# A change to a kernel

A Trainium2 kernel in raw Bass. Each change is traced through the code before it is run; then its result is given, and at the end why.

## The inputs

From the reference program:

~~~python
kernel_name = 'mk_seq_preln_d1_jaxref_r4_16c52b'
_drawn_inputs = setup_inputs
def setup_inputs(seed: int=0):
    np.random.seed(seed)
    _w = jnp.asarray
    def _L0_attn_setup():
        import jax, jax.numpy as jnp
        import numpy as np
        B, N, D = (2, 512, 256)
        H, DH = (16, 64)
        SOFTCLAMP = 50.0
        SCALE = DH ** (-0.5)
        key = jax.random.key(seed)
        ks = jax.random.split(key, 5)
        std = D ** (-0.5)
        return {'x': jax.random.normal(ks[0], (B, N, D), dtype=jnp.float32), 'Wq': jax.random.normal(ks[1], (H * DH, D), dtype=jnp.float32) * std, 'Wk': jax.random.normal(ks[2], (H * DH, D), dtype=jnp.float32) * std, 'Wv': jax.random.normal(ks[3], (H * DH, D), dtype=jnp.float32) * std, 'Wo': jax.random.normal(ks[4], (D, H * DH), dtype=jnp.float32) * std}
    _L0_attn_in = _L0_attn_setup()
    def _L0_ffn_setup():
        import jax, jax.numpy as jnp
        import numpy as np
        D, FF, E, K = (256, 256, 8, 2)
        B, S = (4, 256)
        def _gelu(x):
            return jax.nn.gelu(x, approximate=False)
        key = jax.random.key(seed)
        ks = jax.random.split(key, 12)
        s = 0.02
        return {'x': jax.random.normal(ks[0], (B, S, D), jnp.float32), 'gate_w': jax.random.normal(ks[1], (D, E), jnp.float32) * s, 'gate_b': jnp.zeros((E,), jnp.float32), 'sw1': jax.random.normal(ks[2], (D, FF), jnp.float32) * s, 'sb1': jnp.zeros((FF,), jnp.float32), 'sw2': jax.random.normal(ks[3], (FF, D), jnp.float32) * s, 'sb2': jnp.zeros((D,), jnp.float32), 'w1': jax.random.normal(ks[4], (E, D, FF), jnp.float32) * s, 'b1': jnp.zeros((E, FF), jnp.float32), 'w2': jax.random.normal(ks[5], (E, FF, D), jnp.float32) * s, 'b2': jnp.zeros((E, D), jnp.float32)}
    _L0_ffn_in = _L0_ffn_setup()
    _d = {'L0_attn_x': _L0_attn_in['x'], 'L0_attn_Wq': _L0_attn_in['Wq'], 'L0_attn_Wk': _L0_attn_in['Wk'], 'L0_attn_Wv': _L0_attn_in['Wv'], 'L0_attn_Wo': _L0_attn_in['Wo'], 'L0_ffn_gate_w': _L0_ffn_in['gate_w'], 'L0_ffn_gate_b': _L0_ffn_in['gate_b'], 'L0_ffn_sw1': _L0_ffn_in['sw1'], 'L0_ffn_sb1': _L0_ffn_in['sb1'], 'L0_ffn_sw2': _L0_ffn_in['sw2'], 'L0_ffn_sb2': _L0_ffn_in['sb2'], 'L0_ffn_w1': _L0_ffn_in['w1'], 'L0_ffn_b1': _L0_ffn_in['b1'], 'L0_ffn_w2': _L0_ffn_in['w2'], 'L0_ffn_b2': _L0_ffn_in['b2']}
    _x0 = _d['L0_attn_x']
    _d['L0_attn_x'] = jax.random.normal(jax.random.fold_in(jax.random.key(seed), 1), (16, 512, 256), dtype=_x0.dtype)
    del _x0
    return _d
def setup_inputs(seed=0):
    import zlib
    import numpy as np
    out = dict(_drawn_inputs(seed))
    spreads = {'L0_ffn_gate_b': (0.0, 0.521),
     'L0_ffn_sb1': (0.0, 0.536),
     'L0_ffn_sb2': (0.0, 0.1),
     'L0_ffn_b1': (0.0, 0.8),
     'L0_ffn_b2': (0.0, 0.332)}
    factors = {'L0_ffn_w1': 4.301, 'L0_ffn_w2': 4.011}
    for name, (base, spread) in spreads.items():
        noise = np.random.default_rng([zlib.crc32(name.encode()), seed]).standard_normal(out[name].shape)
        drawn = base * np.exp(spread * noise) if base else spread * noise
        out[name] = jnp.asarray(drawn.astype(out[name].dtype))
    for name, factor in factors.items():
        out[name] = (out[name] * factor).astype(out[name].dtype)
    return out
~~~

## The kernel

This version passes the check below. Parts that the changes do not touch are left out, as marked.

~~~python
from contextlib import ExitStack
import concourse.bass as bass
from concourse import mybir
F32 = mybir.dt.float32
F32R = mybir.dt.float32r
I32 = mybir.dt.int32
ALU = mybir.AluOpType
ACT = mybir.ActivationFunctionType
AX = mybir.AxisListType
P = 128
D = 256
DC = D // P
NSEQ, N = 16, 512
NT = N // P
H, DH = 16, 64
PAIRS = H // 2
HD = H * DH
FF = 256
FC = FF // P
E = 8
NE = E + 1
SOFTCLAMP = 50.0
SCALE = DH ** -0.5
# ... lines 24 to 53 stand in the diff
def block_program(nc, x, wqT, wkT, wvT, woT, gate_w, gate_b_rows, w1s, w1, w2s, w2,
                  b1_cols, b2_twice, sb2_cols, out):
    with ExitStack() as ctx:
        def sb(name, shape, dt=F32, stack=ctx):
            return stack.enter_context(nc.sbuf_tensor(name, shape, dt))
        def ps(name, shape):
# ... lines 60 to 76 stand in the diff
        x_next = sb("x_next", [P, NT, D])
        x_res = sb("x_res", [P, NT, D])
        xnT = [sb(f"xnT{s}", [P, DC, N], F32R) for s in ("h", "l")]
        qkT = [sb(f"qkT{s}", [P, 2, N], F32R) for s in ("h", "l")]
        x2T = qkT
# ... lines 82 to 88 left out
        logit = sb("logit", [P, NT, E])
        row1 = sb("row1", [P, NT, 1])
# ... lines 91 to 95 left out
            prob1 = sb("prob1", [P, 2, N], F32, arena)
# ... lines 97 to 100 left out
        with ExitStack() as arena:
            attnT = sb("attnT", [P, DC, N], F32, arena)
        with ExitStack() as arena:
            hT = [[sb(f"hT{k}{s}", [P, FC, N], F32R, arena) for s in ("h", "l")] for k in range(2)]
# ... lines 105 to 115 stand in the diff
            sb("under_compare", [P, 4 * N], F32, arena)
            greater = sb("greater", [P, NT, E, E], F32, arena)
            equal = sb("equal", [P, NT, E, E], F32, arena)
        def prob(p, u):
            return (prob0[p % 2], prob1, prob2)[u]
        ring = [ps(f"ring{k}", [P, 2, N]) for k in range(2)]
        acc = ps("acc", [P, 2, N])
# ... lines 123 to 131 stand in the diff
        stored = sem("stored")
        ring_full = sem("ring_full")
        act_emptied = sem("act_emptied")
        dve_emptied = sem("dve_emptied")
        turn_hi = sem("turn_hi")
        exp_done = sem("exp_done")
        masked = sem("masked")
        sum_steps = sem("sum_steps")
        den_done = sem("den_done")
        o_steps = sem("o_steps")
# ... lines 142 to 147 stand in the diff
        gate_steps = sem("gate_steps")
        gate_exp = sem("gate_exp")
        turned_gate = sem("turned_gate")
        combine_ready = sem("combine_ready")
        spread = sem("spread")
        h_steps = sem("h_steps")
        y_done = sem("y_done")
        acc_done = sem("acc_done")
# ... lines 156 to 204 stand in the diff
                sp.wait_ge(xnext_loaded, 16)
                sp.wait_ge(out_ready, i + 1)
                sp.dma_start(x_res[:, :, :], x_tiles[i]).then_inc(xres_loaded, 16)
                sp.wait_ge(out_ready, i + 2)
                sp.dma_start(out_tiles[i], x_next[:, :, :]).then_inc(stored, 16)
                stores = sp.to_reg(i * 16 + 16)
                sp.wait_ge(xnext_loaded, 16)
                sp.wait_ge(stored, stores)
        @block.gpsimd
        def _(pool):
# ... lines 215 to 217 left out
            nc.gpsimd.memset(pick_f[:, :, :], 0.0).then_inc(const_ready, 1)
            pool.wait_ge(const_ready, 1)
# ... lines 220 to 223 left out
            nc.gpsimd.affine_select(out=pick_f[:, :, :], in_=pick_f[:, :, :], compare_op=ALU.not_equal,
                                    fill=1.0, base=0, pattern=[[-1, E], [0, P]],
                                    channel_multiplier=1).then_inc(const_ready, 1)
            pool.wait_ge(const_ready, 2)
# ... lines 228 to 233 stand in the diff
                        exps = pool.to_reg(i * 24 + (3 * p + u + 1))
                        pool.wait_ge(const_ready, 3)
                        pool.wait_ge(exp_done, exps)
                        for _, at in SCORE_UNITS[u]:
                            diag = prob(p, u)[:, :, at:at + P]
                            last = nc.gpsimd.affine_select(out=diag, in_=diag, compare_op=ALU.is_ge, fill=0.0,
                                                           base=0, pattern=[[0, 2], [1, P]],
                                                           channel_multiplier=-1)
                        last.then_inc(masked, 1)
# ... lines 243 to 246 left out
                    nc.gpsimd.tensor_tensor(key_sum[:, :, :], t0[:, :, P:N], t13[:, :, 0:N - P],
                                            ALU.add).then_inc(sum_steps, 1)
                    pool.wait_ge(sum_steps, i * 24 + 3 * p + 1)
                    nc.gpsimd.tensor_tensor(key_sum[:, :, P:], key_sum[:, :, P:], t2[:, :, :],
                                            ALU.add).then_inc(sum_steps, 1)
                    pool.wait_ge(sum_steps, i * 24 + 3 * p + 2)
                    nc.gpsimd.tensor_tensor(key_sum[:, :, 2 * P:], key_sum[:, :, 2 * P:], t13[:, :, N - P:],
# ... lines 254 to 272 stand in the diff
                def exponentiate(n):
                    _, p, u = RING[n]
                    cols = prob(p, u)[:, :, :]
                    act.wait_ge(act_emptied, i * ACT_TURN + (ACT_FIRST + emptied(n)[0]))
                    nc.scalar.activation(cols, cols, ACT.Exp, scale=SOFTCLAMP).then_inc(exp_done, 1)
                waiting = None
                for n, (kind, a, b) in enumerate(RING):
                    slot = ring[n % 2]
                    if kind == "scores":
                        p, u = a, b
                        act.wait_ge(ring_full, full(n))
                        nc.scalar.activation(prob(p, u)[:, :, :], slot[:, :, 0:UNIT_COLS[u]],
                                             ACT.Tanh, scale=SCALE / SOFTCLAMP).then_inc(act_emptied, 1)
                        if waiting is not None:
                            exponentiate(waiting)
                        waiting = n
                    elif waiting is not None:
                        exponentiate(waiting)
# ... lines 291 to 300 stand in the diff
                        e = a
                        act.wait_ge(ring_full, full(n))
                        if e >= 1:
                            act.wait_ge(h_steps, i * 26 + (3 * e - 1))
                        for c in range(FC):
                            last = nc.scalar.activation(gelu[:, c, :], slot[:, c, :], ACT.Gelu,
                                                        bias=b1c[:, e, c:c + 1])
                        last.then_inc(act_emptied, 1)
                act.wait_ge(acc_done, i * 2 + 1)
                nc.scalar.activation(yT[:, 0, :], acc[:, 0, :], ACT.Identity,
                                     bias=sb2c[:, 0:1]).then_inc(y_copied, 1)
# ... lines 312 to 319 stand in the diff
                    last = nc.vector.bn_stats(stats[:, t, :], src[:, t, :])
                last.then_inc(ln_steps, 1)
                stats_done = dve.to_reg(steps + 1)
                dve.wait_ge(xnext_loaded, 16)
                dve.wait_ge(ln_steps, stats_done)
                for t in range(NT):
                    last = nc.vector.bn_aggr(mean_var[:, t, :], stats[:, t, :])
                last.then_inc(ln_steps, 1)
# ... lines 328 to 332 left out
                nc.vector.tensor_scalar(rstd[:, :, :].bitcast(I32), var_eps[:, :, :].bitcast(I32), -0.5,
                                        RSQRT_GUESS, ALU.mult, ALU.add).then_inc(ln_steps, 1)
                for k in range(NEWTON):
# ... lines 336 to 342 left out
                    nc.vector.scalar_tensor_tensor(rstd[:, :, :], newton[:, :, :], 1.5, rstd[:, :, :],
                                                   ALU.add, ALU.mult).then_inc(ln_steps, 1)
            def layernorm_apply(src, steps):
                dve.wait_ge(ln_steps, steps + LN_STEPS)
                for t in range(NT):
# ... lines 348 to 385 stand in the diff
                    dve.wait_ge(o_steps, i * 32 + (4 * p + 1))
                    nc.vector.tensor_tensor(norm[:, :], bank_o[:, :], norm[:, :], ALU.mult).then_inc(o_steps, 1)
                    dve.wait_ge(o_steps, i * 32 + (4 * p + 2))
                    if p >= 1:
                        dve.wait_ge(projected, i * PAIRS + p)
                    nc.vector.tensor_copy(oT[0][:, :], norm[:, :]).then_inc(o_steps, 1)
                    dve.wait_ge(o_steps, i * 32 + (4 * p + 3))
                    nc.vector.tensor_tensor(oT[1][:, :], norm[:, :], oT[0][:, :].bitcast(F32),
                                            ALU.subtract).then_inc(o_steps, 1)
# ... lines 395 to 408 stand in the diff
                normalise(PAIRS - 1)
                dve.wait_ge(projected, i * PAIRS + PAIRS)
                nc.vector.tensor_copy(attnT[:, 1, :], acc[:, 1, :]).then_inc(attn_copied, 1)
                dve.wait_ge(turned_attn, i + 1)
                dve.wait_ge(xres_loaded, i * 16 + 16)
                for k, bank in enumerate((bank_o, bank_d)):
                    half = x_res[:, 2 * k:2 * k + 2, :].rearrange("p t d -> p (t d)")
                    last = nc.vector.tensor_tensor(half, half, bank[:, :], ALU.add)
                last.then_inc(x1_ready, 1)
# ... lines 418 to 438 stand in the diff
                then(nc.vector.reciprocal(row1[:, :, :], row1[:, :, :]))
                then(nc.vector.tensor_tensor(prob8[:, :, :], logit[:, :, :],
                                             row1[:, :, :].to_broadcast([P, NT, E]), ALU.mult))
                shape = [P, NT, E, E]
# ... lines 443 to 451 left out
                then(nc.vector.scalar_tensor_tensor(combine[:, :, :], combine[:, :, :], 2.0, prob8[:, :, :],
                                                    ALU.is_lt, ALU.mult))
                then(nc.vector.tensor_copy(combine2[:, :, 0:E], combine[:, :, :]))
# ... lines 455 to 465 stand in the diff
                        nc.vector.tensor_tensor(gelu[:, :, :], gelu[:, :, :],
                                                bank[:, None, :].to_broadcast([P, FC, N]),
# ... lines 468 to 472 left out
                    nc.vector.tensor_copy(hh[:, :, :], gelu[:, :, :]).then_inc(h_steps, 1)
                    dve.wait_ge(h_steps, i * 26 + (3 * e + 1))
# ... lines 475 to 481 stand in the diff
                dve.wait_ge(turned_y, i + 1)
                for k, bank in enumerate((bank_o, bank_d)):
                    half = slice(2 * k, 2 * k + 2)
                    last = nc.vector.tensor_tensor(x_next[:, half, :].rearrange("p t d -> p (t d)"),
                                                   x_res[:, half, :].rearrange("p t d -> p (t d)"),
                                                   bank[:, :], ALU.add)
                last.then_inc(out_ready, 1)
        @block.tensor
        def _(pe):
            def product(dst, w, m, start, stop):
# ... lines 492 to 509 stand in the diff
                        last = product(slot[:, k, :], [a[:, c, t * P:(t + 1) * P] for a in xnT],
                                       [w[:, c, k * N:(k + 1) * N] for w in w_v], c == 0, c == DC - 1)
                last.then_inc(ring_full, 1)
            pe.wait_ge(const_ready, 3)
            pe.wait_ge(xn_ready, 1)
            turn_tokens(ring[0], x_next)
            pe.wait_ge(lo_split, 1)
            pe.wait_ge(dve_emptied, 1)
            for t in range(NT):
                if t >= 2:
                    pe.wait_ge(act_emptied, t - 1)
                project_v(ring[(t + 1) % 2], t)
# ... lines 522 to 528 stand in the diff
                    return i * ACT_TURN + (ACT_FIRST + k)
                def dves(k):
                    return i * DVE_TURN + (DVE_FIRST + k)
                turn = [0]
                def slot_for(*unit):
                    n = turn[0]
                    assert RING[n] == unit
                    turn[0] += 1
                    if n == 0:
                        pe.wait_ge(act_emptied, acts(0))
                    elif n == 1:
                        pe.wait_ge(dve_emptied, dves(0))
                    elif RING[n - 2][0] in EMPTIED_BY_ACT:
                        pe.wait_ge(act_emptied, acts(emptied(n - 2)[0]))
                    else:
                        pe.wait_ge(dve_emptied, dves(emptied(n - 2)[1]))
                    return ring[n % 2]
                def scores(p, u):
                    slot = slot_for("scores", p, u)
                    if u == 0:
                        n = RING.index(("qk", p, 0)) if p else -1
                        pe.wait_ge(dve_emptied, dves(emptied(n)[1] if p else 0))
                    for j, at in SCORE_UNITS[u]:
                        q = slice(j * P, N)
                        for n, (a, b) in enumerate(((0, 0), (0, 1), (1, 0))):
                            for h in range(2):
                                r = slice(h * DH, (h + 1) * DH)
                                last = pe.matmul(slot[:, h, at:at + N - j * P],
                                                 qkT[a][r, 1, j * P:(j + 1) * P], qkT[b][r, 0, q],
                                                 start=(n == 0), stop=(n == 2))
                    last.then_inc(ring_full, 1)
                def values(p):
                    if p == 0:
                        pe.wait_ge(out_ready, i + 1)
                    else:
                        pe.wait_ge(o_steps, i * 32 + (4 * p - 2))
                    units = [(u, j, at) for u in range(3) for j, at in SCORE_UNITS[u]]
                    for k, (u, j, at) in enumerate(units):
                        pe.wait_ge(masked, i * 24 + (3 * p + u + 1))
                        for h in range(2):
                            f = p * P + h * DH
                            pe.matmul(bank_o[h * DH:(h + 1) * DH, j * P:N], v[:, j, f:f + DH],
                                      prob(p, u)[:, h, at:at + N - j * P],
                                      start=(k == 0), stop=(k == len(units) - 1))
                def denominators(p):
                    pe.wait_ge(sum_steps, i * 24 + (3 * p + 3))
                    for h in range(2):
                        pe.matmul(bank_d[h * DH:(h + 1) * DH, 0:P], ones[:, :],
                                  prob(p, 0)[:, h, 0:P], start=True, stop=True)
                    for h in range(2):
                        last = pe.matmul(bank_d[h * DH:(h + 1) * DH, P:N], ones[:, :], key_sum[:, h, :],
                                         start=True, stop=True)
                    last.then_inc(den_done, 1)
                def project_out(p):
                    pe.wait_ge(o_steps, i * 32 + (4 * p + 4))
                    for c in range(DC):
                        last = product(acc[:, c, :], [w[:, p, c * P:(c + 1) * P] for w in w_o],
                                       [a[:, :] for a in oT], p == 0, p == PAIRS - 1)
                    last.then_inc(projected, 1)
                def turn_back(src, done):
                    for t in range(NT):
                        bank = (bank_o, bank_d)[t // 2]
                        for c in range(DC):
                            at = (t % 2) * D + c * P
                            last = pe.transpose(bank[:, at:at + P], src[:, c, t * P:(t + 1) * P], ident[:, :])
# ... lines 594 to 636 stand in the diff
                    for f in range(FC):
                        for c in range(DC):
                            last = product(slot[:, f, :], [w[:, e, c, f * P:(f + 1) * P] for w in w_1],
                                           [a[:, c, :] for a in x2T], c == 0, c == DC - 1)
                    last.then_inc(ring_full, 1)
# ... lines 642 to 647 left out
                def expert_out(e):
                    pe.wait_ge(h_steps, i * 26 + (3 * e + 2))
                    for c in range(DC):
                        for f in range(FC):
                            last = product(acc[:, c, :], [w[:, e, f, c * P:(c + 1) * P] for w in w_2],
                                           [a[:, f, :] for a in hT[e % 2]], e == 0 and f == 0,
                                           e == NE - 1 and f == FC - 1)
                        if e == NE - 1:
                            last.then_inc(acc_done, 1)
# ... lines 657 to 672 stand in the diff
                                  stop=False)
                for e in range(1, NE):
                    if e + 2 < NE:
# ... lines 676 to 682 stand in the diff
                turn_back(yT, turned_y)
                assert turn[0] == len(RING)
_OUT = "out_dram"
def kernel(L0_attn_x, L0_attn_Wq, L0_attn_Wk, L0_attn_Wv, L0_attn_Wo, L0_ffn_gate_w, L0_ffn_gate_b,
# ... lines 687 to 690 left out
    def laid(a):
        return np.ascontiguousarray(a)
    b1 = np.concatenate([np.asarray(L0_ffn_sb1)[None], np.asarray(L0_ffn_b1)])
    arrays = {
        "x": laid(L0_attn_x),
        "wqT": laid(np.asarray(L0_attn_Wq).T),
        "wkT": laid(np.asarray(L0_attn_Wk).T),
# ... lines 698 to 704 stand in the diff
        "w2": laid(L0_ffn_w2),
        "b1_cols": laid(b1.reshape(NE, FC, P).transpose(2, 0, 1)),
# ... lines 707 to 716 left out
~~~

## The check

Each version is built for the chip and then run in the instruction-level simulator with its race detector on. The run must end, and the outputs must be finite and agree with the reference within bounds. A version can fail by a data race, a semaphore race, a deadlock, NaN or inf, wrong values, a read of memory that it has not written, or a refusal by the build. The simulator fills memory that was never written with NaN and refuses most reads of bytes that still belong to an earlier tile.

## Change 1, to the kernel above

~~~diff
--- before.py
+++ after.py
@@ -24,30 +24,34 @@
 EPS = 1e-5
 RSQRT_GUESS = float(0x5F3759DF)
 NEWTON = 3
-STAGES = 2
 LN_STEPS = 4 + 3 * NEWTON
 SCORE_UNITS = [[(0, 0)], [(1, 0), (3, N - P)], [(2, 0)]]
 UNIT_COLS = [N, N, N // 2]
 def ring_plan():
     units = []
     for p in range(PAIRS):
-        units += [("scores", p, u) for u in range(3)]
         if p + 1 < PAIRS:
-            units.append(("qk", p + 1, 0))
+            units += [("scores", p, 0), ("scores", p, 1), ("scores", p, 2), ("qk", p + 1, 0)]
         else:
-            units.append(("turn1", 0, 0))
+            units += [("scores", p, 0), ("turn1", 0, 0), ("scores", p, 1), ("scores", p, 2)]
     units += [("v", t, 0) for t in range(NT)]
     units += [("turn2", 0, 0), ("gate", 0, 0)]
     units += [("hidden", e, 0) for e in range(NE)]
     units += [("qk", 0, 0)]
     return units
 RING = ring_plan()
+TURN2 = RING.index(("turn2", 0, 0))
 EMPTIED_BY_ACT = ("scores", "v", "hidden")
 ACT_FIRST, DVE_FIRST = NT, 2
 RING_FIRST = ACT_FIRST + DVE_FIRST
 ACT_TURN = sum(k[0] in EMPTIED_BY_ACT for k in RING)
 DVE_TURN = len(RING) - ACT_TURN
 assert len(RING) % 2 == 0 and RING_FIRST % 2 == 0
+HI_PARTS = {"turn1": 1, "qk": 2}
+HI_FIRST = sum(HI_PARTS.values())
+HI_TURN = sum(HI_PARTS.get(k[0], 0) for k in RING)
+def hi_parts(n):
+    return sum(HI_PARTS.get(k[0], 0) for k in RING[:n])
 def emptied(n):
     by_act = sum(k[0] in EMPTIED_BY_ACT for k in RING[:n + 1])
     return by_act, n + 1 - by_act
@@ -60,17 +64,25 @@
             return ctx.enter_context(nc.psum_tensor(name, shape, F32))
         def sem(name):
             return ctx.enter_context(nc.semaphore(name))
-        w_qk = [sb(f"w_qk{s}", [P, 2, DC, HD], F32R) for s in ("h", "l")]
-        w_v = [sb(f"w_v{s}", [P, DC, HD], F32R) for s in ("h", "l")]
-        w_o = [sb(f"w_o{s}", [P, PAIRS, D], F32R) for s in ("h", "l")]
-        w_1 = [sb(f"w_1{s}", [P, NE, DC, FF], F32R) for s in ("h", "l")]
-        w_2 = [sb(f"w_2{s}", [P, NE, FC, D], F32R) for s in ("h", "l")]
-        w_g = [sb(f"w_g{s}", [P, DC, E], F32R) for s in ("h", "l")]
+        GATE = DC * E
+        sizes = {"w_qk": 2 * DC * HD, "w_v": DC * HD, "w_o": PAIRS * D, "w_1": GATE + NE * DC * FF,
+                 "w_2": NE * FC * D}
+        split = {name: [sb(f"{name}h", [P, n], F32R)] for name, n in sizes.items()}
+        with ExitStack() as loads:
+            raw = {name: sb(f"{name}_raw", [P, n], F32, loads) for name, n in sizes.items()}
+        for name, n in sizes.items():
+            split[name].append(sb(f"{name}l", [P, n], F32R))
+        w_qk = [w[:, :].rearrange("p (m c f) -> p m c f", m=2, c=DC) for w in split["w_qk"]]
+        w_v = [w[:, :].rearrange("p (c f) -> p c f", c=DC) for w in split["w_v"]]
+        w_o = [w[:, :].rearrange("p (k d) -> p k d", k=PAIRS) for w in split["w_o"]]
+        w_g = [w[:, 0:GATE + P] for w in split["w_1"]]
+        w_1 = [w[:, GATE:].rearrange("p (e c f) -> p e c f", e=NE, c=DC) for w in split["w_1"]]
+        w_2 = [w[:, :].rearrange("p (e c d) -> p e c d", e=NE, c=FC) for w in split["w_2"]]
         b_2 = [sb(f"b_2{s}", [2 * E, D], F32R) for s in ("h", "l")]
         pick = sb("pick", [2 * E, E, P], F32R)
         b1c = sb("b1c", [P, NE, FC])
         sb2c = sb("sb2c", [P, DC])
-        gate_b = sb("gate_b", [P, E])
+        gate_b = sb("gate_b", [E, 1])
         ident = sb("ident", [P, P])
         ones = sb("ones", [P, DH])
         lower = sb("lower", [P, E, E])
@@ -105,11 +117,12 @@
             gelu = sb("gelu", [P, FC, N], F32, arena)
             combineT = sb("combineT", [2 * E, N], F32R, arena)
         with ExitStack() as arena:
+            sb("under_gateT", [P, 5 * FC * N], F32, arena)
+            gateT = sb("gateT", [E, N], F32, arena)
+        with ExitStack() as arena:
             sb("under_yT", [P, 4 * N], F32, arena)
             yT = sb("yT", [P, DC, N], F32, arena)
         with ExitStack() as arena:
-            stage = [sb(f"stage{k}", [P, 2048], F32, arena) for k in range(STAGES)]
-            small = sb("small", [P, DC * E], F32, arena)
             small2 = sb("small2", [2 * E, D], F32, arena)
             pick_f = sb("pick_f", [2 * E, E, P], F32, arena)
         with ExitStack() as arena:
@@ -123,9 +136,10 @@
         bank_o = ps("bank_o", [P, N])
         bank_d = ps("bank_d", [P, N])
         small_loaded = sem("small_loaded")
-        stage_loaded = [sem(f"stage_loaded{k}") for k in range(STAGES)]
         hi_split = sem("hi_split")
         lo_split = sem("lo_split")
+        expert_hi = sem("expert_hi")
+        expert_lo = sem("expert_lo")
         const_ready = sem("const_ready")
         xnext_loaded = sem("xnext_loaded")
         xres_loaded = sem("xres_loaded")
@@ -142,6 +156,10 @@
         projected = sem("projected")
         attn_copied = sem("attn_copied")
         turned_attn = sem("turned_attn")
+        turned2 = sem("turned2")
+        x2_hi = sem("x2_hi")
+        k_projected = sem("k_projected")
+        turned_logits = sem("turned_logits")
         x1_ready = sem("x1_ready")
         ln_steps = sem("ln_steps")
         xn_ready = sem("xn_ready")
@@ -156,49 +174,40 @@
         y_copied = sem("y_copied")
         turned_y = sem("turned_y")
         out_ready = sem("out_ready")
-        pieces = [
-            ([(wvT.rearrange("(c p) f -> p c f", p=P), 0, 2048)], [w[:, :] for w in w_v], (DC, HD)),
-            ([(wqT.rearrange("(c p) f -> p c f", p=P), 0, 2048)], [w[:, 0] for w in w_qk], (DC, HD)),
-            ([(wkT.rearrange("(c p) f -> p c f", p=P), 0, 2048)], [w[:, 1] for w in w_qk], (DC, HD)),
-            ([(woT.rearrange("(k p) d -> p k d", p=P), 0, 2048)], [w[:, :] for w in w_o], (PAIRS, D)),
+        def rows(a):
+            return a.rearrange("(c p) f -> p c f", p=P)
+        def cols(name, a, b, src):
+            return raw[name][:, a:b].rearrange("p (a b) -> p a b", b=src.shape[2]), src
+        one = DC * FF
+        loads = [
+            cols("w_v", 0, DC * HD, rows(wvT)),
+            cols("w_qk", 0, DC * HD, rows(wqT)),
+            cols("w_qk", DC * HD, 2 * DC * HD, rows(wkT)),
+            cols("w_o", 0, PAIRS * D, rows(woT)),
+            cols("w_1", 0, GATE, rows(gate_w)),
+            cols("w_1", GATE, GATE + one, rows(w1s)),
+            cols("w_1", GATE + one, GATE + NE * one, w1.rearrange("e (c p) f -> p (e c) f", p=P)),
+            cols("w_2", 0, one, rows(w2s)),
+            cols("w_2", one, NE * one, w2.rearrange("e (c p) f -> p (e c) f", p=P)),
         ]
-        for shared, routed, dst in ((w1s, w1, w_1), (w2s, w2, w_2)):
-            one = DC * FF
-            pieces.append((
-                [(shared.rearrange("(c p) f -> p c f", p=P), 0, one),
-                 (routed[0:2].rearrange("e (c p) f -> p (e c) f", p=P), one, 3 * one)],
-                [w[:, 0:3].rearrange("p e c f -> p (e c) f") for w in dst], (3 * DC, FF)))
-            for e0 in (2, 5):
-                pieces.append((
-                    [(routed[e0:e0 + 3].rearrange("e (c p) f -> p (e c) f", p=P), 0, 3 * one)],
-                    [w[:, e0 + 1:e0 + 4].rearrange("p e c f -> p (e c) f") for w in dst], (3 * DC, FF)))
-        NPIECES = len(pieces)
-        NPARTS = [0] * STAGES
-        piece_loaded = []
-        for k, (srcs, _, _) in enumerate(pieces):
-            NPARTS[k % STAGES] += len(srcs)
-            piece_loaded.append(16 * NPARTS[k % STAGES])
-        def staged(k):
-            (a, b) = pieces[k][2]
-            return stage[k % STAGES][:, 0:a * b].rearrange("p (a b) -> p a b", a=a)
+        loaded = [sem(f"loaded{k}") for k in range(len(loads))]
+        attention_parts = [("w_v", 0, DC * HD, 0), ("w_qk", 0, DC * HD, 1),
+                           ("w_qk", DC * HD, 2 * DC * HD, 2), ("w_o", 0, PAIRS * D, 3)]
+        expert_parts = [("w_1", 0, GATE + one, 5), ("w_1", GATE + one, GATE + NE * one, 6),
+                        ("w_2", 0, one, 7), ("w_2", one, NE * one, 8)]
         x_tiles = x.rearrange("s (t p) d -> s p t d", p=P)
         out_tiles = out.rearrange("s (t p) d -> s p t d", p=P)
         block = ctx.enter_context(nc.Block())
         @block.sync
         def _(sp):
             sp.dma_start(x_next[:, :, :], x_tiles[0]).then_inc(xnext_loaded, 16)
-            for k, (srcs, _, _) in enumerate(pieces):
+            for k, (dst, src) in enumerate(loads):
+                sp.dma_start(dst, src).then_inc(loaded[k], 16)
                 if k == 3:
-                    sp.dma_start(small[:, :], gate_w.rearrange("(c p) e -> p c e", p=P)).then_inc(small_loaded, 16)
                     sp.dma_start(small2[:, :], b2_twice).then_inc(small_loaded, 16)
                     sp.dma_start(b1c[:, :, :], b1_cols).then_inc(small_loaded, 16)
                     sp.dma_start(sb2c[:, :], sb2_cols).then_inc(small_loaded, 16)
                     sp.dma_start(gate_b[:, :], gate_b_rows).then_inc(small_loaded, 16)
-                if k >= STAGES:
-                    sp.wait_ge(lo_split, k - STAGES + 1)
-                for src, a, b in srcs:
-                    dst = stage[k % STAGES][:, a:b].rearrange("p (a b) -> p a b", b=src.shape[2])
-                    sp.dma_start(dst, src).then_inc(stage_loaded[k % STAGES], 16)
             sp.wait_ge(ring_full, 1)
             with sp.Fori(0, NSEQ) as i:
                 sp.dma_start(x_next[:, :, :], x_tiles[(i + 1) % NSEQ]).then_inc(xnext_loaded, 16)
@@ -228,6 +237,15 @@
             nc.gpsimd.affine_select(out=pick_f[:, :, :], in_=pick_f[:, :, :], compare_op=ALU.not_equal,
                                     fill=1.0, base=-E, pattern=[[-1, E], [0, P]],
                                     channel_multiplier=1).then_inc(const_ready, 1)
+            for k, (name, a, b, load) in enumerate(expert_parts):
+                if load == 5:
+                    pool.wait_ge(loaded[4], 16)
+                pool.wait_ge(loaded[load], 16)
+                nc.gpsimd.tensor_copy(split[name][0][:, a:b], raw[name][:, a:b]).then_inc(expert_hi, 1)
+                pool.wait_ge(expert_hi, k + 1)
+                nc.gpsimd.tensor_tensor(split[name][1][:, a:b], raw[name][:, a:b],
+                                        split[name][0][:, a:b].bitcast(F32),
+                                        ALU.subtract).then_inc(expert_lo, 1)
             with pool.Fori(0, NSEQ) as i:
                 for p in range(PAIRS):
                     for u in range(3):
@@ -254,19 +272,16 @@
                                             ALU.add).then_inc(sum_steps, 1)
         @block.scalar
         def _(act):
-            def split_hi(k):
-                act.wait_ge(stage_loaded[k % STAGES], piece_loaded[k])
-                nc.scalar.copy(pieces[k][1][0], staged(k)).then_inc(hi_split, 1)
-            for k in range(3):
-                split_hi(k)
+            for name, a, b, load in attention_parts:
+                act.wait_ge(loaded[load], 16)
+                nc.scalar.copy(split[name][0][:, a:b], raw[name][:, a:b]).then_inc(hi_split, 1)
             def copy_v(slot, t, full):
                 act.wait_ge(ring_full, full)
                 nc.scalar.copy(v[:, t, :], slot[:, :, :].rearrange("p a n -> p (a n)")).then_inc(act_emptied, 1)
-            for k in range(3, NPIECES):
-                split_hi(k)
             for t in range(NT):
                 copy_v(ring[(t + 1) % 2], t, t + 2)
-            act.wait_ge(lo_split, NPIECES)
+            act.wait_ge(small_loaded, 16 * 4)
+            act.wait_ge(gate_steps, 2)
             with act.Fori(0, NSEQ) as i:
                 def full(n):
                     return i * len(RING) + (RING_FIRST + n + 1)
@@ -291,10 +306,16 @@
                         waiting = None
                     if kind == "v":
                         copy_v(slot, a, full(n))
-                        if a == 1:
+                        if a == 0:
                             act.wait_ge(projected, i * PAIRS + PAIRS)
                             nc.scalar.copy(attnT[:, 0, :], acc[:, 0, :]).then_inc(attn_copied, 1)
                         if a == NT - 1:
+                            for c in range(DC):
+                                if c == 0:
+                                    act.wait_ge(turned2, i + 1)
+                                else:
+                                    act.wait_ge(ring_full, full(TURN2))
+                                nc.scalar.copy(x2T[0][:, c, :], ring[TURN2 % 2][:, c, :]).then_inc(x2_hi, 1)
                             act.wait_ge(gate_steps, i * 12 + 4)
                             nc.scalar.activation(logit[:, :, :], logit[:, :, :], ACT.Exp).then_inc(gate_exp, 1)
                     if kind == "hidden":
@@ -312,8 +333,10 @@
         @block.vector
         def _(dve):
             def split_lo(k):
+                name, a, b, _ = attention_parts[k]
                 dve.wait_ge(hi_split, k + 1)
-                nc.vector.tensor_tensor(pieces[k][1][1], staged(k), pieces[k][1][0].bitcast(F32),
+                nc.vector.tensor_tensor(split[name][1][:, a:b], raw[name][:, a:b],
+                                        split[name][0][:, a:b].bitcast(F32),
                                         ALU.subtract).then_inc(lo_split, 1)
             def layernorm_stats(src, steps):
                 for t in range(NT):
@@ -348,38 +371,39 @@
                     last = nc.vector.tensor_scalar(x_next[:, t, :], src[:, t, :], mean_var[:, t, 0:1],
                                                    rstd[:, t, :], ALU.subtract, ALU.mult)
                 last.then_inc(xn_ready, 1)
-            def empty_split(dst, slot, full, his):
+            def split_hi_lo(dst, src, his):
+                nc.vector.tensor_copy(dst[0], src).then_inc(turn_hi, 1)
+                dve.wait_ge(turn_hi, his)
+                return nc.vector.tensor_tensor(dst[1], src, dst[0].bitcast(F32), ALU.subtract)
+            def empty_turned(slot, full, his):
                 dve.wait_ge(ring_full, full)
-                nc.vector.tensor_copy(dst[0][:, :, :], slot[:, :, :]).then_inc(turn_hi, 1)
-                dve.wait_ge(turn_hi, his)
-                nc.vector.tensor_tensor(dst[1][:, :, :], slot[:, :, :], dst[0][:, :, :].bitcast(F32),
-                                        ALU.subtract).then_inc(dve_emptied, 1)
+                split_hi_lo([a[:, :, :] for a in xnT], slot[:, :, :], his + 1).then_inc(dve_emptied, 1)
+            def empty_qk(slot, full, his, ks):
+                dve.wait_ge(k_projected, ks)
+                split_hi_lo([a[:, 1, :] for a in qkT], slot[:, 1, :], his + 1)
+                dve.wait_ge(ring_full, full)
+                split_hi_lo([a[:, 0, :] for a in qkT], slot[:, 0, :], his + 2).then_inc(dve_emptied, 1)
             dve.wait_ge(xnext_loaded, 16)
             layernorm_stats(x_next, 0)
             layernorm_apply(x_next, 0)
             split_lo(0)
             dve.wait_ge(const_ready, 3)
             nc.vector.tensor_copy(pick[:, :, :], pick_f[:, :, :]).then_inc(out_ready, 1)
-            empty_split(xnT, ring[0], 1, 1)
-            split_lo(1)
-            split_lo(2)
-            dve.wait_ge(small_loaded, 16 * 5)
-            g3 = small[:, :].rearrange("p (c e) -> p c e", c=DC)
-            nc.vector.tensor_copy(w_g[0][:, :, :], g3)
+            empty_turned(ring[0], 1, 0)
+            for k in range(1, len(attention_parts)):
+                split_lo(k)
+            dve.wait_ge(small_loaded, 16 * 4)
             nc.vector.tensor_copy(b_2[0][:, :], small2[:, :]).then_inc(gate_steps, 1)
             dve.wait_ge(gate_steps, 1)
-            nc.vector.tensor_tensor(w_g[1][:, :, :], g3, w_g[0][:, :, :].bitcast(F32), ALU.subtract)
             nc.vector.tensor_tensor(b_2[1][:, :], small2[:, :], b_2[0][:, :].bitcast(F32),
                                     ALU.subtract).then_inc(gate_steps, 1)
             dve.wait_ge(gate_steps, 2)
-            for k in range(3, NPIECES):
-                split_lo(k)
-            empty_split(qkT, ring[1], RING_FIRST, 2)
+            empty_qk(ring[1], RING_FIRST, 1, 1)
             with dve.Fori(0, NSEQ) as i:
                 def full(n):
                     return i * len(RING) + (RING_FIRST + n + 1)
                 def his(n):
-                    return i * (DVE_TURN - 1) + (DVE_FIRST + emptied(n)[1] - (n > RING.index(("gate", 0, 0))))
+                    return i * HI_TURN + (HI_FIRST + hi_parts(n))
                 def normalise(p):
                     dve.wait_ge(den_done, i * 8 + (p + 1))
                     nc.vector.reciprocal(norm[:, :], bank_d[:, :]).then_inc(o_steps, 1)
@@ -395,14 +419,14 @@
                 for p in range(PAIRS):
                     if p == 6:
                         layernorm_apply(x_next, i * (2 * LN_STEPS) + LN_STEPS)
+                    if p + 1 == PAIRS:
+                        n = RING.index(("turn1", 0, 0))
+                        empty_turned(ring[n % 2], full(n), his(n))
                     if p >= 1:
                         normalise(p - 1)
                     if p + 1 < PAIRS:
                         n = RING.index(("qk", p + 1, 0))
-                        empty_split(qkT, ring[n % 2], full(n), his(n))
-                    else:
-                        n = RING.index(("turn1", 0, 0))
-                        empty_split(xnT, ring[n % 2], full(n), his(n))
+                        empty_qk(ring[n % 2], full(n), his(n), i * PAIRS + (p + 2))
                     if p == 5:
                         dve.wait_ge(xnext_loaded, i * 16 + 32)
                         layernorm_stats(x_next, i * (2 * LN_STEPS) + LN_STEPS)
@@ -418,21 +442,24 @@
                 dve.wait_ge(x1_ready, i + 1)
                 layernorm_stats(x_res, i * (2 * LN_STEPS) + 2 * LN_STEPS)
                 layernorm_apply(x_res, i * (2 * LN_STEPS) + 2 * LN_STEPS)
-                n = RING.index(("turn2", 0, 0))
-                empty_split(x2T, ring[n % 2], full(n), his(n))
+                for c in range(DC):
+                    dve.wait_ge(x2_hi, i * DC + (c + 1))
+                    last = nc.vector.tensor_tensor(x2T[1][:, c, :], ring[TURN2 % 2][:, c, :],
+                                                   x2T[0][:, c, :].bitcast(F32), ALU.subtract)
+                last.then_inc(dve_emptied, 1)
                 n = RING.index(("gate", 0, 0))
-                gates = ring[n % 2][:, 0, 0:NT * E].rearrange("p (t e) -> p t e", t=NT)
+                dve.wait_ge(ring_full, full(n))
+                nc.vector.tensor_scalar(gateT[:, :], ring[n % 2][0:E, 0, :], gate_b[:, :], None,
+                                        ALU.add).then_inc(dve_emptied, 1)
+                gates = bank_d[:, 0:NT * E].rearrange("p (t e) -> p t e", t=NT)
                 step = [0]
                 def then(ins):
                     step[0] += 1
                     ins.then_inc(gate_steps, 1)
                     dve.wait_ge(gate_steps, i * 12 + (2 + step[0]))
-                dve.wait_ge(ring_full, full(n))
-                nc.vector.tensor_tensor(logit[:, :, :], gates, gate_b[:, None, :].to_broadcast([P, NT, E]),
-                                        ALU.add).then_inc(dve_emptied, 1)
-                dve.wait_ge(dve_emptied, i * DVE_TURN + (DVE_FIRST + emptied(n)[1]))
-                then(nc.vector.tensor_reduce(row1[:, :, :], logit[:, :, :], AX.X, ALU.max))
-                then(nc.vector.tensor_tensor(logit[:, :, :], logit[:, :, :],
+                dve.wait_ge(turned_logits, i + 1)
+                then(nc.vector.tensor_reduce(row1[:, :, :], gates, AX.X, ALU.max))
+                then(nc.vector.tensor_tensor(logit[:, :, :], gates,
                                              row1[:, :, :].to_broadcast([P, NT, E]), ALU.subtract))
                 dve.wait_ge(gate_exp, i + 1)
                 then(nc.vector.tensor_reduce(row1[:, :, :], logit[:, :, :], AX.X, ALU.add))
@@ -455,11 +482,12 @@
                 then(nc.vector.tensor_tensor(combine2[:, :, E:], combine[:, :, :],
                                              combine2[:, :, 0:E].bitcast(F32), ALU.subtract))
                 assert step[0] == 12
-                dve.wait_ge(turned_gate, i + 1)
-                nc.vector.tensor_copy(combineT[:, :], bank_d[0:2 * E, :]).then_inc(combine_ready, 1)
                 for e in range(NE):
                     n = RING.index(("hidden", e, 0))
                     dve.wait_ge(act_emptied, i * ACT_TURN + (ACT_FIRST + emptied(n)[0]))
+                    if e == 1:
+                        dve.wait_ge(turned_gate, i + 1)
+                        nc.vector.tensor_copy(combineT[:, :], bank_d[0:2 * E, :]).then_inc(combine_ready, 1)
                     if e >= 1:
                         bank = bank_o if e % 2 else bank_d
                         dve.wait_ge(spread, i * 8 + e)
@@ -475,7 +503,7 @@
                     nc.vector.tensor_tensor(hl[:, :, :], gelu[:, :, :], hh[:, :, :].bitcast(F32),
                                             ALU.subtract).then_inc(h_steps, 1)
                 n = RING.index(("qk", 0, 0))
-                empty_split(qkT, ring[n % 2], full(n), his(n))
+                empty_qk(ring[n % 2], full(n), his(n), i * PAIRS + (PAIRS + 1))
                 dve.wait_ge(acc_done, i * 2 + 2)
                 nc.vector.tensor_scalar(yT[:, 1, :], acc[:, 1, :], sb2c[:, 1:2], None,
                                         ALU.add).then_inc(y_copied, 1)
@@ -492,18 +520,20 @@
                 pe.matmul(dst, w[0], m[0], start=start, stop=False)
                 pe.matmul(dst, w[0], m[1], start=False, stop=False)
                 return pe.matmul(dst, w[1], m[0], start=False, stop=stop)
-            def turn_tokens(slot, src):
+            def turn_tokens(slot, src, first=None):
                 for c in range(DC):
                     for t in range(NT):
                         last = pe.transpose(slot[:, c, t * P:(t + 1) * P], src[:, t, c * P:(c + 1) * P],
                                             ident[:, :])
+                    if first is not None and c == 0:
+                        last.then_inc(first, 1)
                 last.then_inc(ring_full, 1)
             def project_qk(slot, p):
-                for m in range(2):
+                for m in (1, 0):
                     for c in range(DC):
                         last = product(slot[:, m, :], [w[:, m, c, p * P:(p + 1) * P] for w in w_qk],
                                        [a[:, c, :] for a in xnT], c == 0, c == DC - 1)
-                last.then_inc(ring_full, 1)
+                    last.then_inc(k_projected if m else ring_full, 1)
             def project_v(slot, t):
                 for k in range(2):
                     for c in range(DC):
@@ -522,7 +552,7 @@
             pe.wait_ge(lo_split, 3)
             pe.wait_ge(act_emptied, NT - 1)
             project_qk(ring[1], 0)
-            pe.wait_ge(lo_split, NPIECES)
+            pe.wait_ge(lo_split, len(attention_parts))
             pe.wait_ge(gate_steps, 2)
             with pe.Fori(0, NSEQ) as i:
                 def acts(k):
@@ -594,43 +624,44 @@
                     last.then_inc(done, 1)
                 for p in range(PAIRS):
                     scores(p, 0)
+                    if p + 1 == PAIRS:
+                        slot = slot_for("turn1", 0, 0)
+                        pe.wait_ge(xn_ready, i * 2 + 2)
+                        turn_tokens(slot, x_next)
+                    scores(p, 1)
                     if p >= 1:
                         denominators(p - 1)
-                    scores(p, 1)
                     if 2 <= p < PAIRS - 1:
                         project_out(p - 2)
                     scores(p, 2)
                     if p + 1 < PAIRS:
                         project_qk(slot_for("qk", p + 1, 0), p + 1)
                     else:
-                        slot = slot_for("turn1", 0, 0)
-                        pe.wait_ge(xn_ready, i * 2 + 2)
-                        turn_tokens(slot, x_next)
                         project_out(p - 2)
                     values(p)
                 last_pair = PAIRS - 1
+                denominators(last_pair)
                 slot = slot_for("v", 0, 0)
                 n = RING.index(("turn1", 0, 0))
                 pe.wait_ge(dve_emptied, dves(emptied(n)[1]))
                 project_v(slot, 0)
-                denominators(last_pair)
                 project_out(last_pair - 1)
+                project_out(last_pair)
                 project_v(slot_for("v", 1, 0), 1)
-                project_out(last_pair)
-                project_v(slot_for("v", 2, 0), 2)
                 pe.wait_ge(attn_copied, i * 2 + 2)
                 turn_back(attnT, turned_attn)
+                project_v(slot_for("v", 2, 0), 2)
                 project_v(slot_for("v", 3, 0), 3)
                 slot = slot_for("turn2", 0, 0)
                 pe.wait_ge(xn_ready, i * 2 + 3)
-                turn_tokens(slot, x_next)
+                turn_tokens(slot, x_next, turned2)
                 slot = slot_for("gate", 0, 0)
+                pe.wait_ge(expert_lo, len(expert_parts))
                 n = RING.index(("turn2", 0, 0))
                 pe.wait_ge(dve_emptied, dves(emptied(n)[1]))
-                for t in range(NT):
-                    for c in range(DC):
-                        last = product(slot[:, 0, t * E:(t + 1) * E], [a[:, c, t * P:(t + 1) * P] for a in x2T],
-                                       [w[:, c, :] for w in w_g], c == 0, c == DC - 1)
+                for c in range(DC):
+                    last = product(slot[:, 0, :], [w[:, c * E:c * E + P] for w in w_g],
+                                   [a[:, c, :] for a in x2T], c == 0, c == DC - 1)
                 last.then_inc(ring_full, 1)
                 def hidden(e):
                     slot = slot_for("hidden", e, 0)
@@ -657,16 +688,22 @@
                     if e < NE - 1:
                         last.then_inc(y_done, 1)
                 hidden(0)
+                n = RING.index(("gate", 0, 0))
+                pe.wait_ge(dve_emptied, dves(emptied(n)[1]))
+                for t in range(NT):
+                    last = pe.transpose(bank_d[:, t * E:(t + 1) * E], gateT[:, t * P:(t + 1) * P],
+                                        ident[0:E, 0:E])
+                last.then_inc(turned_logits, 1)
                 hidden(1)
+                hidden(2)
                 pe.wait_ge(gate_steps, i * 12 + (2 + 12))
                 for t in range(NT):
                     last = pe.transpose(bank_d[0:2 * E, t * P:(t + 1) * P], combine2[:, t, :].bitcast(F32),
                                         ident[:, :])
                 last.then_inc(turned_gate, 1)
-                hidden(2)
+                expert_out(0)
                 pe.wait_ge(combine_ready, i + 1)
                 spread_weight(1)
-                expert_out(0)
                 for c in range(DC):
                     for w in b_2:
                         pe.matmul(acc[:, c, :], w[:, c * P:(c + 1) * P], combineT[:, :], start=False,
@@ -676,7 +713,7 @@
                         hidden(e + 2)
                     if e + 1 < NE:
                         spread_weight(e + 1)
-                    if e == NE - 1:
+                    if e == NE - 2:
                         project_qk(slot_for("qk", 0, 0), 0)
                     expert_out(e)
                 pe.wait_ge(y_copied, i * 2 + 2)
@@ -698,7 +735,7 @@
         "wvT": laid(np.asarray(L0_attn_Wv).T),
         "woT": laid(np.asarray(L0_attn_Wo).T),
         "gate_w": laid(L0_ffn_gate_w),
-        "gate_b_rows": laid(np.broadcast_to(np.asarray(L0_ffn_gate_b), (P, E))),
+        "gate_b_rows": laid(np.asarray(L0_ffn_gate_b).reshape(E, 1)),
         "w1s": laid(L0_ffn_sw1),
         "w1": laid(L0_ffn_w1),
         "w2s": laid(L0_ffn_sw2),
~~~

### Trace

1. The hunks in order:
   - Ring plan: `turn1` moves to after `scores(7,0)`; `HI_PARTS`, `HI_FIRST` and `HI_TURN` count `turn_hi`.
   - SBUF: five flat `hi` weight tensors, a `raw` arena, then five `lo` tensors; `gate_b` becomes [8,1]; `gateT` is added; `small2` and `pick_f` move to the arena base.
   - Semaphores: `loaded[k]`, `expert_hi`, `expert_lo`, `turned2`, `x2_hi`, `k_projected`, `turned_logits`.
   - SP: loads go to `raw` with no stage waits.
   - Pool: splits the expert weights before its loop.
   - ACT: splits four attention parts, copies `attnT` 0 at v0, and makes the high half of `x2T`.
   - DVE: `empty_turned`, `empty_qk`, the gate path through `gateT` and `bank_d`; `combineT` moves to e == 1.
   - PE: K is projected before Q; `denominators(p - 1)` moves behind `scores(p, 1)`; the v, turn-back, gate and expert orders change.
   - Host: `gate_b` shape.

2. Does `raw` hold bytes that `lo` destroys too early? The sizes are 4096, 2048, 2048, 4624 and 4608 words, with the same order for `raw` and `lo`, so each `lo` lies exactly on its own `raw`. The lo subtraction reads and writes each element in place, after `hi_split` k+1 or `expert_hi` k+1. Nothing reads `raw` later. Pool part 0 covers columns 0 to 528 and waits for loads 4 and 5. This closes.

3. Do the moved arenas collide? `pick_f` and `small2` now lie where the probability buffers start. ACT waits for `gate_steps` 2, which DVE reaches after both have been read. `gateT` starts at word 5120; four hT tensors of 1024 words plus `gelu` put `combineT` at 5120 as well. `combineT` is written after `turned_gate`, which PE issues after reading `gateT`; the next `gateT` write follows a gate `ring_full` behind all `combineT` matmuls. This closes.

4. Gate operands: `w[:, c * E:c * E + P]` takes columns 0..127 and 8..135 of 144; rows 0..7 of the output are the eight gates, and the rest are finite and unused. DVE reads `ring[...][0:E, 0, :]`, one PSUM input plus an [8,1] SBUF scalar. The transposes [8,128] to [128,8] fill 32 columns of `bank_d`, all that DVE reads. Earlier readers of `bank_d` finish before `xn_ready` 2i+3. This closes.

5. `k_projected` counts one in the preamble and eight per sequence. At i=0, p=0 DVE waits for 2; at p=6 for 8; at the end for 9; at i=1, p=0 for 10. These match. K occupies bank `slot[:, 1, :]` and Q the other, so DVE reads K while PE writes Q in another bank. The `qkT` rows for K were last read by matmuls issued earlier; the Trainium skill's TensorE page states that matmuls complete in program order. `turn_hi` gains 1 + 2 up front, then 2*8 + 1 = 17 per sequence, as `HI_TURN` gives.

6. Ring near pair 7: scores0 is 28, turn1 29, scores1 30, scores2 31, v0 32. scores2 waits for DVE to empty turn1; DVE does that before `normalise(6)`, so it does not wait for the later `denominators(6)`. `xn_ready` 2i+2 comes at p=6. No cycle appears.

7. Expert tail: `hidden(2)` needs hidden 0 emptied by ACT. DVE e=0 needs no `turned_gate`. DVE e=1 needs ACT hidden 1, which needs `h_steps` 2. `expert_out(0)` then waits for `h_steps` 2, and `spread_weight(1)` for `combine_ready`. At e=7 the qk projection needs hidden 7 emptied, hence `h_steps` 20, given by DVE e=6 after spread 6. This runs through.

8. The moved denominators. Before the change PE issued
   `scores(p, 0)`, `denominators(p - 1)`, `scores(p, 1)`.
   `denominators(p - 1)` begins with `pe.wait_ge(sum_steps, i * 24 + (3 * p + 3))`, whose inner p is p-1. So for p=1 the `ring_full` of `scores(1,1)` came after `sum_steps` 3. Now `scores(p, 1)` is issued first. What depended on that wait?

9. `prob(p, u)` returns `(prob0[p % 2], prob1, prob2)[u]`: only unit 0 has two buffers. For unit 1 ACT runs `act.wait_ge(ring_full, full(n))` and writes `prob(p, u)` with Tanh. Pool's sums for pair 0 read `t13[:, :, 0:N - P]` in the first add and `t13[:, :, N - P:]` in the third. The definitions of `t0`, `t13`, `t2` are left out, but the column ranges match unit 1's layout (key tile 1 at 0, key tile 3 at N-P), and `denominators` uses only `prob(p, 0)` and `key_sum`, so `t13` must come from unit 1; no separate copy instruction is accounted for in the three `sum_steps` per pair.

10. Could another wait order Pool's pair-0 sums before ACT's write of `prob1` for pair 1?
    - `values(0)` waits for `masked` 1, 2, 3. Pool increments those before the adds, so they do not cover them.
    - `scores(1,0)` waits for qk 1 emptied by DVE. At p=0 DVE runs no `normalise`, so no `den_done` lies behind it.
    - `scores(1,1)` is ring unit 5; its slot waits for unit 3, qk 1, the same count.
    - ACT's Tanh waits only for `ring_full`; `exponentiate` waits for ACT's own `act_emptied`. Neither touches `sum_steps`.
    - Pool's mask for (1,0) stands behind the sums, but nothing on the way to this Tanh waits for it.
    Thus the Tanh may write `prob1` while Pool still reads pair 0's values.

11. A middle trip, p=4: qk 4 emptied by DVE follows `normalise(2)`, which proves the sums of pair 2, not pair 3. The hole repeats. At p=7 scores1 waits for unit 28 and ACT; turn1 emptied precedes `normalise(6)`. It stays open. At p=0 of the next sequence `denominators(7)` stands well before, so that edge holds.

12. `prob2`: `scores(p,2)` now follows `denominators(p - 1)`, so its overwrite is ordered. `prob0` of pair p overwrites pair p-2, whose sums were waited for in the preceding turn. The fault is limited to unit 1.

13. Weighing: no build refusal, hang or unwritten read emerged. The certain finding is a write by ACT to `prob1` with nothing ordering it after Pool's key-sum reads, from pair 1 of the first sequence, on every schedule as a missing edge. The forecast is a data race.

Verdict before the run: it fails with a data race (chance of passing: 5 in 100).

### Result

The version failed with a data race.

~~~text
RaceCondition: Single-core race (core 0)
WRITE(prob1) without proper synchronization with prior op READ(prob1) which is Pool instruction #28, but this WRITE is only synchronized with Pool instructions through #25.
Prior Instruction I-163 :  PL TensorTensor wait:S[sum_steps]>=R[Pool_tmp_147] out=[dt.float32@key_sum_set+256:[[768, 128], [384, 2], [1, 128]]] in=[dt.float32@key_sum_set+256:[[768, 128], [384, 2], [1, 128]], dt.float32@prob1_set+384:[[1024, 128], [512, 2], [1, 128]]] op=AluOpType.add  update:S[sum_steps]++1
Current Instruction I-403 : ACT Activation wait:S[ring_full]>=R[Activation_tmp_400] out=[dt.float32@prob1_set:[[1024, 128], [1, 1024]]] in=[dt.float32@ring1_set:[[1024, 128], [1, 1024]], 0, 0.0025, 0] func=ActivationFunctionType.Tanh  update:S[act_emptied]++1
~~~

## Trying a fix

Step 10 found this: ACT's Tanh I-403 writes `prob1` while Pool's add I-163 (Pool #28) may still read it; ACT is ordered only through #25. The Tanh needs `sum_steps` 3p. Waiting there keeps PE's new order, whereas moving `denominators(p - 1)` back undoes it.

~~~diff
--- before.py
+++ after.py
@@ -296,4 +296,6 @@
                     if kind == "scores":
                         p, u = a, b
+                        if u == 1 and p >= 1:
+                            act.wait_ge(sum_steps, i * 24 + 3 * p)
                         act.wait_ge(ring_full, full(n))
                         nc.scalar.activation(prob(p, u)[:, :, :], slot[:, :, 0:UNIT_COLS[u]],
~~~

Pair p-1 ends at count 3p, so every read of `prob1` by Pool precedes the Tanh. ACT has issued all exponentials of pair p-1 by then, and Pool's next increment needs `exp_done` from pair p, so neither a cycle nor a semaphore race appears. Pair 0 stays covered by `denominators(7)`. The PSUM and SBUF totals do not move. The remaining risk is a fault elsewhere in this wide change, such as the gate path, that the first race hid. Chance of passing: 85 in 100.

The patched version failed with a data race.

~~~text
RaceCondition: Single-core race (core 0)
WRITE(norm) without proper synchronization with prior op READ(norm) which is DVE instruction #119, but this WRITE is only synchronized with DVE instructions through #118.
Prior Instruction I-1081 : DVE TensorTensor wait:S[o_steps]>=R[DVE_tmp_1078] out=[dt.float32r@oTl_set:[[512, 128], [1, 512]]] in=[dt.float32@norm_set:[[512, 128], [1, 512]], dt.float32@oTh_set:[[512, 128], [1, 512]]] op=AluOpType.subtract  update:S[o_steps]++1
Current Instruction I-1083 : DVE Reciprocal wait:S[den_done]>=R[DVE_tmp_1043] out=[dt.float32@norm_set:[[512, 128], [1, 512]]] in=[dt.float32@bank_d_set:[[512, 128], [1, 512]]]  update:S[o_steps]++1
~~~

### A second try, on top of the first

The first fault, on `prob1`, is gone; the run now shows another that it hid. DVE's subtract I-1081, the last step of `normalise`, reads `norm`; the next Reciprocal I-1083 overwrites it after waiting only for `den_done`, so it is ordered through #118, not #119. Elsewhere `empty_qk` stands between two calls, and its `turn_hi` wait proves the older subtract. For pair 7 that role was `empty_split` of `turn1`; change 1 put `empty_turned` before `normalise(p - 1)`, leaving `normalise(6)` and `normalise(7)` adjacent. `values(7)` waits only for count 26 of `o_steps`, and `denominators(7)` precedes PE's `project_out(6)`, which waits for 28. DVE must itself wait for 28 before `normalise(PAIRS - 1)`; moving `empty_turned` back would tie `turn1` to the denominators that now follow `scores(7, 1)`.

~~~diff
--- before.py
+++ after.py
@@ -433,4 +433,5 @@
                         dve.wait_ge(xnext_loaded, i * 16 + 32)
                         layernorm_stats(x_next, i * (2 * LN_STEPS) + LN_STEPS)
+                dve.wait_ge(o_steps, i * 32 + 4 * (PAIRS - 1))
                 normalise(PAIRS - 1)
                 dve.wait_ge(projected, i * PAIRS + PAIRS)
~~~

Seven pairs of four increments make 28 above each sequence's base of 32i, so the wait is met exactly when the subtract of pair 6 ends. It depends only on DVE's own past work, so it cannot deadlock, and the next increment follows it. The gate steps and the two halves of `empty_qk` look ordered by their own waits. What remains is a fault later in the sequence that both races hid. Chance of passing: 84 in 100.

The patched version passed the check.

The last run confirms that both reported pairs are ordered: ACT's Tanh behind Pool's sums, DVE's Reciprocal behind the older read of `norm`. No run tested the `o_steps` wait alone, and the patched version was not run on a chip. It cures both faults with counts 3p and 28. It gives up the overlap of the unit-1 Tanh with Pool's previous sums; PE's new order stays. It is not the only place for the first wait: PE could wait for the same count before it issues `scores(p, 1)`. No run tried that.

## Why change 1 failed

The deciding rule is from the message and the Trainium skill's overview page: engines run in parallel and are ordered only by semaphores. Before the change, PE passed its wait on pair p-1's `sum_steps` in `denominators(p - 1)` before it issued `scores(p, 1)`, so the `ring_full` that released ACT also proved Pool's reads of `prob1`.

The second message shows that, for the race detector, program order within DVE does not by itself order a write of `norm` after an earlier instruction's read; a wait or an explicit drain must prove that read complete. Before the change, the `turn_hi` wait in the `turn1` split, which stood between `normalise(6)` and `normalise(7)`, did so.

On the first fault a chip is exposed too: a Tanh that arrives early would corrupt the sums. No chip run shows it. For `norm` the runs show only the simulator's verdict.

The trace in hindsight. The forecast was right. Steps 8 to 10 decided it. Recounted: `scores(1,1)` is unit 5 on `ring[1]`, which agrees with the message's `ring1_set`, and the lost `sum_steps` target was 3.

Step 9 inferred from left-out definitions that `t13` is unit 1's buffer; the message settles this with `prob1_set+384`. Its Pool #25 and #28 also fit step 10's claim that the masks precede the three adds. The later holes in step 11 were not reported by any run, though the repair covers every pair from 1.

The passes in steps 2 to 7 agree with the patched version, which keeps those lines. The trace did not ask what orders the reuse of `norm` between `normalise(6)` and `normalise(7)`, now that `empty_turned` stands before both. The second run reported that race once the first was gone.

To carry over. When a wait is moved in an engine's stream, list the signals and instructions that used to follow it, and check each reused tile whose overwrite, on another engine or on the same one, was ordered by one of them.
